# A change to a kernel

A Trainium2 kernel in raw Bass. Each change is traced through the code before it is run; then its result is given, and at the end why.

## The inputs

From the reference program:

~~~python
kernel_name = 'mk_macaron_d1_jaxref_r8_4f28b4'
~~~

The reference program's inputs, by name, type and shape:

~~~text
L0_attn_hidden_states: float32 [4, 512, 512]
L0_attn_Wqkv: float32 [1536, 512]
L0_attn_q_ln_w: float32 [512]
L0_attn_q_ln_b: float32 [512]
L0_attn_k_ln_w: float32 [512]
L0_attn_k_ln_b: float32 [512]
L0_attn_Wout: float32 [512, 512]
L0_ffn_W_gate: float32 [512, 8]
L0_ffn_b_gate: float32 [8]
L0_ffn_W_e: float32 [8, 512, 512]
L0_ffn_b_e: float32 [8, 512]
~~~

## The kernel

This version passes the check below. Parts that the changes do not touch are left out, as marked.

~~~python
import concourse.bass as bass
from concourse import mybir
from contextlib import ExitStack
F32 = mybir.dt.float32
F32R = mybir.dt.float32r
BF16 = mybir.dt.bfloat16
I32 = mybir.dt.int32
U32 = mybir.dt.uint32
ALU = mybir.AluOpType
ACT = mybir.ActivationFunctionType
X_AXIS = mybir.AxisListType.X
P = 128
D = 512
B, SEQ = 4, 512
TOKENS = B * SEQ
TILES = TOKENS // P
QT = SEQ // P
C = D // P
E = 8
H = 32
HD = D // H
HG = 4
NG = B * H // HG
VW = 32
# ... lines 25 to 30 left out
SCORE_ROWS = 3 * HD + BIAS_ROWS
FULL_ROWS = SCORE_ROWS + MAX_ROWS
SLOTS = NG // B
AHEAD = 4
# ... lines 35 to 38 left out
class Chain:
    def __init__(self, engine, sem, base=0, passed=None):
        self.engine, self.sem, self.base, self.n, self.passed = engine, sem, base, 0, passed
# ... lines 42 to 51 left out
        for par in range(2):
# ... lines 53 to 69 left out
class Memory:
    sems = []
    def __init__(self, nc, ctx, prefix):
        self.nc, self.ctx, self.prefix = nc, ctx, prefix
    def sb(self, name, shape, dt=F32):
        return self.ctx.enter_context(self.nc.sbuf_tensor(f"{self.prefix}_{name}", shape, dt))
    def ps(self, name, width=512):
        return self.ctx.enter_context(self.nc.psum_tensor(f"{self.prefix}_{name}", [P, width], F32))
    def sem(self, name):
        sem = self.nc.alloc_semaphore(name=f"{self.prefix}_{name}")
        Memory.sems.append(sem)
        return sem
# ... lines 82 to 89 left out
def rows(dram, t, n=P):
    return dram[bass.ds(t * n, n), :]
def split_matmuls(nc, out, x_hi, x_lo, w_hi, w_lo):
    for c in range(C):
# ... lines 94 to 96 left out
        last = nc.tensor.matmul(out, x_lo[:, s], w_hi(c), start=False, stop=(c == C - 1))
    return last
def make_identity(nc, pool, ident, zeroed, done):
    nc.gpsimd.memset(ident[:, :], 0.0).then_inc(zeroed, 1)
    pool.wait_ge(zeroed, 1)
    nc.gpsimd.affine_select(out=ident[:, :], in_=ident[:, :], compare_op=ALU.not_equal, fill=1.0, base=0,
                            pattern=[[-1, P]], channel_multiplier=1).then_inc(done, 1)
class Stacks:
    def __init__(self, nc, ctx, q_dram, k_dram, bias_dram):
        m = Memory(nc, ctx, "st")
        self.q_dram, self.k_dram, self.bias_dram = q_dram, k_dram, bias_dram
        self.q = [m.sb(f"q{i}", [P, 2, SEQ], F32R) for i in range(AHEAD)]
        self.k = [m.sb(f"k{i}", [P, 2, SEQ], F32R) for i in range(AHEAD)]
        self.ident = m.sb("ident", [P, P])
        self.ident_r = m.sb("ident_r", [P, P], F32R)
        self.masks = [m.sb(f"masks{i}", [P, 5, P], BF16) for i in range(2)]
        self.loaded = [m.sem(f"loaded{i}") for i in range(SLOTS)]
        self.zeroed, self.masks_done, self.swapped = m.sem("zeroed"), m.sem("masks_done"), m.sem("swapped")
# ... lines 115 to 117 left out
        for half, base in self.halves():
# ... lines 119 to 125 left out
        for half, base in self.halves():
# ... lines 127 to 133 left out
def qkv_block(nc, st, x1, w_turned, ln_params, bias_const, q_dram, k_dram, v_dram, bias_dram):
    with ExitStack() as ctx:
# ... lines 136 to 138 left out
        ident, ident_r = st.ident, st.ident_r
        lnp = m.sb("lnp", [P, 4, C])
        x = [m.sb(f"x{i}", [P, D]) for i in range(2)]
        xn = [m.sb(f"xn{i}", [P, D]) for i in range(2)]
# ... lines 143 to 158 left out
        zeroed, ident_done, vals_set = m.sem("zeroed"), m.sem("ident_done"), m.sem("vals_set")
        ident_r_done = m.sem("ident_r_done")
        scaled = m.sem("scaled")
        xn_done, tr_done = m.sem("xn_done"), m.sem("tr_done")
# ... lines 163 to 180 left out
        def _(sp):
# ... lines 182 to 184 left out
            def load_x(t, par):
                sp.wait_ge(xn_done, t - 1)
                sp.dma_start(x[par][:, :], rows(x1, t)).then_inc(x_loaded[par], 16)
            def store_v(t, par):
                sp.wait_ge(clip_done[2], t + 1)
                sp.dma_start(rows(v_dram, t), vals[par][:, :, :].rearrange("p h w -> p (h w)")).then_inc(v_stored[par], 16)
# ... lines 191 to 211 left out
            for half, base in st.halves():
                other = HALF_ROWS - base
                sp.dma_start(st.masks[1][base:base + HALF_ROWS, :, :], st.masks[0][other:other + HALF_ROWS, :, :]).then_inc(st.swapped, 16)
# ... lines 215 to 229 left out
        def _(pool):
            make_identity(nc, pool, ident, zeroed, ident_done)
            for par in range(2):
                nc.gpsimd.memset(vals[par][:, :, HD:VW], 0.0).then_inc(zeroed, 1)
            pool.wait_ge(zeroed, 3)
# ... lines 235 to 237 left out
            nc.gpsimd.memset(masks[:, :, :], 0.0).then_inc(st.zeroed, 1)
            pool.wait_ge(st.zeroed, 1)
            nc.gpsimd.affine_select(out=masks[:, 0, :], in_=masks[:, 0, :], compare_op=ALU.not_equal, fill=1.0, base=0,
                                    pattern=[[-1, P]], channel_multiplier=1).then_inc(st.masks_done, 1)
            nc.gpsimd.affine_select(out=masks[:, 1:3, :], in_=masks[:, 1:3, :], compare_op=ALU.is_ge, fill=NEG, base=0,
                                    pattern=[[0, 2], [-1, P]], channel_multiplier=1).then_inc(st.masks_done, 1)
            nc.gpsimd.affine_select(out=masks[:, 3:5, :], in_=masks[:, 3:5, :], compare_op=ALU.is_ge, fill=NEG, base=0,
                                    pattern=[[0, 2], [1, P]], channel_multiplier=-1).then_inc(st.masks_done, 1)
# ... lines 246 to 253 left out
        def _(pe):
            pe.wait_ge(ident_done, 1)
            def transpose(t, par):
                pe.wait_ge(xn_done, t + 1)
                at_least(pe, lo_done, t - 1)
                for c in range(C):
                    last = nc.tensor.transpose(t_ps[par][:, c * P:(c + 1) * P], xn[par][:, c * P:(c + 1) * P], ident[:, :])
                last.then_inc(tr_done, 1)
# ... lines 262 to 268 left out
            def turn(t, par, s):
                pe.wait_ge(unit_done, 2 * t + s + 1)
                at_least(pe, affine_done, 2 * (t - 1) + s + 1)
                for c in range(C):
                    last = nc.tensor.transpose(s_ps[s][:, c * P:(c + 1) * P], normed[s][par][:, c * P:(c + 1) * P], ident[:, :])
                last.then_inc(turn_done, 1)
# ... lines 275 to 290 left out
        def _(act):
            def weight_hi(s):
                nc.scalar.activation(weight_cols(w_hi, s), weight_cols(w_turned, s), ACT.Copy).then_inc(w_hi_done, 1)
            weight_hi(0)
            weight_hi(1)
            def hi(t, par):
                act.wait_ge(tr_done, t + 1)
                at_least(act, proj_done[2], t - 1)
                nc.scalar.activation(xT_hi[par][:, :], t_ps[par][:, :], ACT.Copy).then_inc(hi_done, 1)
            def affine(t, par, s):
                act.wait_ge(turn_done, 2 * t + s + 1)
                at_least(act, part_lo, 2 * (t - 2) + s + 1)
                for c in range(C):
                    last = nc.scalar.activation(whole[s][par][:, c, :], s_ps[s][:, c * P:(c + 1) * P], ACT.Identity,
                                                bias=lnp[:, 2 * s + 1, c:c + 1], scale=lnp[:, 2 * s, c:c + 1])
                last.then_inc(affine_done, 1)
# ... lines 307 to 323 left out
        def _(dve):
            def norm(t, par):
# ... lines 326 to 328 left out
                layernorm_steps(nc, chain, x[par][:, :], xn[par][:, :], ln).then_inc(xn_done, 1)
# ... lines 330 to 343 left out
            def unit(t, par):
                ahead = not (isinstance(t, int) and t + 2 >= TILES)
                base = QK_LINKS * t - (2 * max(0, t + 2 - TILES) if isinstance(t, int) else 0)
# ... lines 347 to 360 left out
                if ahead:
                    dve.wait_ge(tr_done, t + 1)
                    nc.vector.tensor_scalar(xn[par][:, :], x[par][:, :], mv3[:, 2, 0:1], rstd3[:, 2:3],
                                            ALU.subtract, ALU.mult).then_inc(xn_done, 1)
                at_least(dve, turn_done, 2 * (t - 1))
                for s in range(2):
                    nc.vector.tensor_scalar(normed[s][par][:, :].rearrange("p (c d h) -> p c d h", c=C, h=8),
                                            clipped[s][par][:, :].rearrange("p (c h d) -> p c d h", c=C, h=8), mv3[:, s, 0:1],
                                            rstd3[:, s:s + 1], ALU.subtract, ALU.mult).then_inc(unit_done, 1)
# ... lines 370 to 373 left out
            dve.wait_ge(ident_done, 1)
            nc.vector.tensor_copy(ident_r[:, :], ident[:, :]).then_inc(ident_r_done, 1)
# ... lines 376 to 382 left out
            nc.vector.tensor_scalar(lnp[:, 0:2, :], lnp[:, 0:2, :], HD ** -0.5, None, ALU.mult).then_inc(scaled, 1)
# ... lines 384 to 388 left out
QK_LINKS = 6 + RSQRT_LINKS
# ... lines 390 to 415 left out
def attention_block(nc, st, v_dram, o_dram, w_out, wo_turned):
    with ExitStack() as ctx:
        m = Memory(nc, ctx, "att")
        RING = 4
        st.q += [m.sb(f"q_st{i}", [P, 2, SEQ], F32R) for i in range(AHEAD, SLOTS)]
        st.k += [m.sb(f"k_st{i}", [P, 2, SEQ], F32R) for i in range(AHEAD, SLOTS)]
        q_st, k_st, masks, ident, ident_r, stack_loaded = st.q, st.k, st.masks, st.ident, st.ident_r, st.loaded
# ... lines 423 to 433 left out
        v_loaded = [m.sem(f"v_loaded{i}") for i in range(RING)]
# ... lines 435 to 452 left out
        def _(sp):
# ... lines 454 to 456 left out
            def load_v(n):
                at_least(sp, pv_done, n - RING + 1)
                src_v = v_dram[bass.ds((n // SLOTS) * SEQ, SEQ), bass.ds((n % SLOTS) * (HG * VW), HG * VW)]
                sp.dma_start(v_sb[n % RING][:, :, :], src_v.rearrange("(j p) w -> p j w", p=P)).then_inc(v_loaded[n % RING], 16)
            def max_rows(n):
                sp.wait_ge(m_rows_done, n + 1)
                for half, base in halves():
                    for part_of in range(2):
                        row = base + SCORE_ROWS + part_of
                        src = m_rows[n % 2][4 * part_of + 2 * half:4 * part_of + 2 * half + 2, :]
                        sp.dma_start(q_st[n % SLOTS][row:row + 1, :, :].bitcast(F32), src.bitcast(F32)).then_inc(m_loaded[n % 2], 16)
# ... lines 468 to 490 left out
        def _(pool):
            for n in range(NG):
                pool.wait_ge(comb_done, n + 1)
                at_least(pool, mT_done, n - 1)
                flat = part[n % 2][:, :, :, :].rearrange("p a b s -> p (a b) s")
                nc.gpsimd.tensor_copy(m_parts[n % 2][:, 0, :, :], flat).then_inc(m_hi_done, 1)
# ... lines 497 to 500 left out
        def _(pe):
            pe.wait_ge(st.swapped, 32)
            def mask_unit(banks, where, kind):
                for c in range(2):
                    for half, base in halves():
# ... lines 506 to 508 left out
                        nc.tensor.matmul(blocks_of(banks[half], where), mine[:, 0, :], rhs, start=(c == 0), stop=False,
                                         skip_group_check=True)
            def scores(n, u):
# ... lines 512 to 523 left out
                for pair, i, at in todo:
                    w = (i + 1) * P
                    for half, base in halves():
                        rows_at = slice(base, base + SCORE_ROWS)
                        last = nc.tensor.matmul(banks[half][:, at:at + w], q_st[slot][rows_at, pair, i * P:(i + 1) * P],
                                                k_st[slot][rows_at, pair, 0:w], start=False, stop=True, skip_group_check=True)
                last.then_inc(s_done, 1)
            def turn_max(n):
# ... lines 532 to 534 left out
                for i, seg in enumerate((0, 4, 6, 5)):
                    last = nc.tensor.matmul(bank[0:2 * HG, i * P:(i + 1) * P], m_parts[n % 2][:, :, :, seg], ident_r[:, :],
                                            start=True, stop=True)
                last.then_inc(mT_done, 1)
            def scores_by_key(n, u):
# ... lines 540 to 547 left out
                for pair, j, at in todo:
                    w = SEQ - j * P
                    for half, base in halves():
                        rows_at = slice(base, base + FULL_ROWS)
                        last = nc.tensor.matmul(banks[half][:, at:at + w], k_st[slot][rows_at, pair, j * P:(j + 1) * P],
                                                q_st[slot][rows_at, pair, j * P:SEQ], start=False, stop=True, skip_group_check=True)
                last.then_inc(st_done, 1)
            def values(n, piece):
                j, c0, c1, exps = ((0, 0, 256, 6), (0, 256, 512, 6), (1, 0, 384, 8), (3, 0, 128, 8), (2, 0, 256, 10))[piece]
                pe.wait_ge(exp_done, 2 * T_UNITS * n + exps)
                if piece == 0:
                    pe.wait_ge(v_loaded[n % RING], 16 * (n // RING + 1))
                    at_least(pe, oT_done, n)
                for h in range(HG):
                    col = prob_cols(h // 2, h % 2, j)
                    last = nc.tensor.matmul(pv_ps[VW * h:VW * (h + 1), j * P + c0:j * P + c1], v_sb[n % RING][:, j, VW * h:VW * (h + 1)],
                                            prob[n % 2][:, col + c0:col + c1], start=(piece == 0), stop=True, skip_group_check=True)
                if piece == 4:
                    last.then_inc(pv_done, 1)
            def turn_out(n):
# ... lines 568 to 571 left out
                for i in range(QT):
                    last = nc.tensor.transpose(bank[:, 512 + i * P:512 + (i + 1) * P], oT[n % 2][:, i * P:(i + 1) * P], ident[:, :])
                last.then_inc(turn_done, 1)
# ... lines 575 to 581 left out
            for r in range(C):
                for c in range(C):
                    last = nc.tensor.transpose(wo_banks[r][:, c * P:(c + 1) * P], wo_stage[:, r, c * P:(c + 1) * P], ident[:, :])
                last.then_inc(wo_tr, 1)
# ... lines 586 to 655 left out
        def _(dve):
# ... lines 657 to 672 left out
            def normalise(n):
# ... lines 674 to 681 left out
                nc.vector.tensor_tensor(out, turned[:, :, :, 0:HD], rden[:, :, :, :].to_broadcast([P, QT, HG, HD]),
                                        ALU.mult).then_inc(o_done, 1)
# ... lines 684 to 691 left out
                    combine(n)
WQ_PAIRS = 3 * D // (2 * P)
SLOT_TILES = 2 * TOKENS // P + E - 1
TAB = SLOT_TILES + 1
# ... lines 696 to 703 stand in the diff
        self.row_of = m.sb("row_of", [P, TAB], I32)
        self.expert_of = m.sb("expert_of", [1, TAB], I32)
# ... lines 706 to 711 stand in the diff
    turns = (total - first - 1) // ring
    with engine.Fori(0, turns) as i:
        for k in range(ring):
            step(first + ring * i + k, (first + k) % ring)
# ... lines 716 to 719 left out
def route_block(nc, prefix, ex, x_in, xn_dram, acc, w_gate, b_gate, w_e, b_e, o_dram=None, wo_turned=None, w_qkv=None, w_turned=None):
    proj = o_dram is not None
    with ExitStack() as ctx:
        m = Memory(nc, ctx, prefix)
        w_stage, x = ([ex.bias[:, (2 * k + i) * 2 * D:(2 * k + i + 1) * 2 * D].rearrange("p (c n) -> p c n", c=2)
# ... lines 725 to 732 stand in the diff
        t_ps = [m.ps(f"t_ps{i}") for i in range(2)]
        if w_qkv is not None:
            wq_ps = [m.ps(f"wq_ps{i}") for i in range(4)]
        g_ps = m.ps("g_ps")
        route_ps = m.ps("route_ps")
        if proj:
            wo_hi = m.sb("wo_hi", [P, C, D], F32R)
            wo_lo = m.sb("wo_lo", [P, C, D], F32R)
            o = [m.sb(f"o{i}", [P, D]) for i in range(2)]
            oT_hi = [m.sb(f"oT_hi{i}", [P, C * P], F32R) for i in range(2)]
            oT_lo = [m.sb(f"oT_lo{i}", [P, C * P], F32R) for i in range(2)]
            o_ps = [m.ps(f"o_ps{i}") for i in range(2)]
            y_ps = [m.ps(f"y_ps{i}") for i in range(2)]
        TE = TILES * E
# ... lines 747 to 759 stand in the diff
        before = m.sb("before", [P, P], BF16)
        logits = m.sb("logits", [P, TILES, E])
        eq = m.sb("eq", [P, TILES, E])
        work = m.sb("work", [P, 2 * TE])
# ... lines 764 to 773 left out
        base = m.sb("base", [P, 2, E])
        mixed = m.sb("mixed", [P, E])
        over = m.sb("over", [P, E, TILES])
        n_tiles = m.sb("n_tiles", [P, E])
        ends = m.sb("ends", [P, E])
        begins = m.sb("begins", [P, E])
        slot = m.sb("slot", [P, TILES, 2])
# ... lines 781 to 793 stand in the diff
        w_hi_done, w_lo_done = m.sem("w_hi_done"), m.sem("w_lo_done")
        g_loaded, bias_loaded = m.sem("g_loaded"), m.sem("bias_loaded")
        zeroed, ident_done, const_done = m.sem("zeroed"), m.sem("ident_done"), m.sem("const_done")
        x_loaded = [m.sem(f"x_loaded{i}") for i in range(2)]
        x_stored = [m.sem(f"x_stored{i}") for i in range(2)]
        xn_stored = [m.sem(f"xn_stored{i}") for i in range(2)]
        o_loaded = [m.sem(f"o_loaded{i}") for i in range(2)]
        xn_done, tr_done, copied = (m.sem(n) for n in ("xn_done", "tr_done", "copied"))
        gate_done = m.sem("gate_done")
        o_tr, o_hi, o_lo, y_done, sum_done = (m.sem(n) for n in ("o_tr", "o_hi", "o_lo", "y_done", "sum_done"))
        wq_loaded = [m.sem(f"wq_loaded{i}") for i in range(2)]
# ... lines 805 to 810 stand in the diff
        def pair_rows(dram, u):
            return dram[2 * P * u:2 * P * (u + 1), :].rearrange("(k p) d -> p k d", p=P)
        @block.sync
        def _(sp):
# ... lines 815 to 820 left out
            def load_o(t):
                if t >= 2:
                    sp.wait_ge(o_tr, t - 1)
                sp.dma_start(o[t % 2][:, :], rows(o_dram, t)).then_inc(o_loaded[t % 2], 16)
            def store_x(u):
                sp.wait_ge(sum_done if proj else x_loaded[u % 2], 2 * u + 2 if proj else 16 * (u // 2 + 1))
                sp.dma_start(pair_rows(acc, u), x[u % 2][:, :, :]).then_inc(x_stored[u % 2], 16)
            def store_xn(u):
                sp.wait_ge(xn_done, 2 * u + 2)
                sp.dma_start(pair_rows(xn_dram, u), xn[u % 2][:, :, :]).then_inc(xn_stored[u % 2], 16)
# ... lines 831 to 839 left out
            sp.dma_start(g_raw[:, :, :], w_gate.rearrange("(c p) e -> p c e", p=P)).then_inc(g_loaded, 16)
            sp.dma_start(bg_bc[:, :], b_gate.rearrange("(a e) -> a e", a=1).to_broadcast([P, E])).then_inc(bias_loaded, 16)
# ... lines 842 to 870 left out
            for par in range(2):
                sp.wait_ge(x_stored[par], 16 * (PAIRS // 2))
            sp.wait_ge(xn_done, TILES)
            sp.wait_ge(w_lo_done, TILES)
            sp.dma_start(ex.bias[:, :], b_e.rearrange("(a e) h -> a (e h)", a=1).to_broadcast([P, E * D])).then_inc(ex.bias_loaded, 16)
            sp.wait_ge(bias_loaded, 16)
            for par in range(2):
                sp.wait_ge(xn_stored[par], 16 * (PAIRS // 2))
        @block.gpsimd
        def _(pool):
            make_identity(nc, pool, ident, zeroed, ident_done)
# ... lines 882 to 903 stand in the diff
            pe.wait_ge(g_loaded, 16)
            if proj:
                pe.wait_ge(wo_lo_done, 1)
            def transpose4(bank, source):
                for c in range(C):
                    last = nc.tensor.transpose(bank[:, c * P:(c + 1) * P], source[:, c * P:(c + 1) * P], ident[:, :])
                return last
# ... lines 911 to 919 left out
            def transpose(t):
                pe.wait_ge(xn_done, t + 1)
                at_least(pe, copied, t - 1)
                transpose4(t_ps[t % 2], xn[t // 2 % 2][:, t % 2, :]).then_inc(tr_done, 1)
            def gate(t):
                pe.wait_ge(copied, t + 1)
                for c in range(C):
                    last = nc.tensor.matmul(g_ps[:, t * E:(t + 1) * E], xT[t % 2][:, c * P:(c + 1) * P], g_raw[:, c, :],
                                            start=(c == 0), stop=(c == C - 1))
                last.then_inc(gate_done, 1)
# ... lines 930 to 932 left out
            for u in range(PAIRS + 2):
# ... lines 934 to 936 left out
                if proj and u < PAIRS:
                    for t in (2 * u, 2 * u + 1):
                        out_proj(t)
                        if u + 1 < PAIRS:
                            o_transpose(t + 2)
                if 1 <= u <= PAIRS:
# ... lines 943 to 946 left out
                for k in range(2):
                    at_least(pe, wq_out, 2 * n + k - 3)
                    transpose4(wq_ps[(2 * n + k) % 4], w_stage[n % 2][:, k, :]).then_inc(wq_tr, 1)
# ... lines 950 to 973 stand in the diff
        @block.scalar
        def _(act):
            if proj:
                nc.scalar.activation(wo_hi[:, :, :], wo_turned[:, :, :], ACT.Copy).then_inc(wo_hi_done, 1)
# ... lines 978 to 981 left out
            def copy(t):
                act.wait_ge(tr_done, t + 1)
                at_least(act, gate_done, t - 1)
                nc.scalar.activation(xT[t % 2][:, :], t_ps[t % 2][:, :], ACT.Copy).then_inc(copied, 1)
            def weights(n):
                act.wait_ge(w_loaded[n % 2], 16 * (n // 2 + 1))
                nc.scalar.activation(ex.w_hi[:, 2 * n:2 * n + 2, :], w_stage[n % 2][:, :, :], ACT.Copy).then_inc(w_hi_done, 1)
# ... lines 989 to 1009 left out
        def _(dve):
# ... lines 1011 to 1018 left out
            def add_x(t):
                row = x[t // 2 % 2][:, t % 2, :]
                dve.wait_ge(y_done, t + 1)
                nc.vector.tensor_tensor(row, y_ps[t % 2][:, :], row, ALU.add).then_inc(sum_done, 1)
# ... lines 1023 to 1030 left out
            for u in range(PAIRS):
# ... lines 1032 to 1038 left out
                if proj:
                    add_x(2 * u + 1)
                    if u + 1 < PAIRS:
# ... lines 1042 to 1046 left out
                if u >= 2:
                    dve.wait_ge(tr_done, 2 * u - 2)
                    dve.wait_ge(xn_stored[p], 16 * (u // 2))
                for k in range(2):
# ... lines 1051 to 1057 stand in the diff
            chain(nc.vector.tensor_tensor(logits[:, :, :], g_ps[:, 0:TE].rearrange("p (t e) -> p t e", e=E),
                                          bg_bc[:, :].rearrange("p (a e) -> p a e", a=1).to_broadcast(three), ALU.add))
            for k, source in enumerate((logits, rest)):
                chain(nc.vector.tensor_reduce(best[:, :, 0], source[:, :, :], X_AXIS, ALU.max))
                chain(nc.vector.tensor_tensor(eq[:, :, :], source[:, :, :], best[:, :, :].to_broadcast(three), ALU.is_equal))
                chain(nc.vector.scalar_tensor_tensor(val[:, :, :], eq[:, :, :], -100.0, n_expert[:, :, :], ALU.mult, ALU.add))
                chain(nc.vector.tensor_reduce(low[:, :, 0], val[:, :, :], X_AXIS, ALU.min))
                chain(nc.vector.tensor_tensor(pick[k][:, :, :], val[:, :, :], low[:, :, :].to_broadcast(three), ALU.is_equal))
                if k == 0:
                    chain(nc.vector.scalar_tensor_tensor(rest[:, :, :], pick[0][:, :, :], NEG, logits[:, :, :], ALU.mult, ALU.add))
            chain(nc.vector.tensor_tensor(picked[:, :, :], pick[0][:, :, :], pick[1][:, :, :], ALU.add))
            chain(nc.vector.scalar_tensor_tensor(val[:, :, :], picked[:, :, :], -100.0, n_expert[:, :, :], ALU.mult, ALU.add))
# ... lines 1070 to 1080 left out
            chain(nc.vector.tensor_scalar(base[:, 0, :], begins[:, :], float(P), None, ALU.mult))
            chain(nc.vector.tensor_tensor(base[:, 1, :], base[:, 0, :], totals[:, 0, :], ALU.add))
            four = [P, TILES, 2 * E]
            flat = "p t k e -> p t (k e)"
            chain(nc.vector.tensor_tensor(slot_e[:, :, :, :].rearrange(flat),
                                          base[:, :, :].rearrange("p (a k) e -> p a (k e)", a=1).to_broadcast(four),
                                          rank_ps.rearrange("p (t n) -> p t n", n=2 * E), ALU.add))
            chain(nc.vector.tensor_tensor(slot_e[:, :, :, :].rearrange(flat), slot_e[:, :, :, :].rearrange(flat),
                                          pair[:, :, :, :].rearrange(flat), ALU.mult))
            chain(nc.vector.tensor_reduce(slot[:, :, :].rearrange("p t k -> p (t k)"),
                                          slot_e[:, :, :, :].rearrange("p t k e -> p (t k) e"), X_AXIS, ALU.add))
# ... lines 1092 to 1114 stand in the diff
                                          n_tile[0:1, :].rearrange("p (s a) -> p s a", a=1).to_broadcast([1, TAB, E]), ALU.is_equal))
# ... lines 1116 to 1149 stand in the diff
        @block.gpsimd
        def _(pool):
# ... lines 1152 to 1169 stand in the diff
                pool.wait_ge(y_done, s + 1)
                if s >= 2:
                    pool.wait_ge(added[(s - 2) % RING], 16 * ((s - 2) // RING + 2))
                if s >= 1:
                    turns = (s - 1) // RING + 1
                    before = pool.value_load(ex.before_of[0:1, s:s + 1], min_val=16 * turns, max_val=16 * turns + 16)
                    pool.wait_ge(added[(s - 1) % RING], before)
                    pool.sem_inc(passed, 1)
                nc.gpsimd.indirect_dma_start(out=acc[:, :], out_offset=bass.IndirectOffsetOnAxis(ap=ex.row_of[:, s:s + 1], axis=0),
                                             in_=y[s % RING], in_offset=None, compute_op=ALU.add,
                                             bounds_check=TOKENS - 1, oob_is_err=False).then_inc(added[s % RING], 16)
            for r in range(RING):
# ... lines 1182 to 1188 stand in the diff
                for c in range(C):
                    last = nc.tensor.transpose(t_ps[r % 2][:, c * P:(c + 1) * P], xg[r][:, c * P:(c + 1) * P], ident[:, :])
                last.then_inc(tr_done, 1)
            transpose(0, 0)
            def step(s, r):
                if not known(s, N - 1):
                    transpose(s + 1, (r + 1) % RING)
                expert = pe.value_load(ex.expert_of[0:1, bass.ds(s, 1)], min_val=0, max_val=E - 1)
                pe.wait_ge(lo_done, s + 1)
                at_least(pe, zb_done, s - 1)
                split_matmuls(nc, z_ps[r % 2][:, :], xT_hi[r % 2], xT_lo[r % 2],
                              lambda c: ex.w_hi[:, bass.ds(expert * C + c, 1), :].rearrange("p a n -> p (a n)"),
                              lambda c: ex.w_lo[:, bass.ds(expert * C + c, 1), :].rearrange("p a n -> p (a n)")).then_inc(z_done, 1)
            ring_loop(pe, step, N, RING, FIRST)
        @block.scalar
        def _(act):
            def hi(s, r):
                act.wait_ge(tr_done, s + 1)
# ... lines 1207 to 1216 left out
        def _(dve):
# ... lines 1218 to 1222 left out
            dve.wait_ge(ex.bias_loaded, 16)
            def step(s, r):
# ... lines 1225 to 1228 left out
                if not (isinstance(s, int) and s < RING):
                    dve.wait_ge(added[r], 16 * (s // RING) + 16)
                nc.vector.tensor_tensor(y[r], z_ps[r % 2][:, :], ex.bias[:, bass.ds(expert * D, D)],
                                        ALU.add).then_inc(zb_done, 1)
            ring_loop(dve, step, N, RING, FIRST)
def macaron(nc, x, w_qkv, q_w, q_b, k_w, k_b, w_out, w_gate, b_gate, w_e, b_e, bias_const, out):
    def scratch(name, shape):
        return nc.dram_tensor(name, shape, F32, kind="Internal").ap()
    acc1 = scratch("acc1", [TOKENS, D])
    acc2 = out.rearrange("b s d -> (b s) d")
    xn = scratch("xn", [TOKENS, D])
    q_dram, k_dram = scratch("q_parts", [NG * P, SEQ]), scratch("k_parts", [NG * P, SEQ])
    v_dram, o_dram = scratch("v_vals", [TOKENS, H * VW]), scratch("o_vals", [TOKENS, D])
    bias_dram = scratch("bias_rows", [2, BIAS_ROWS + MAX_ROWS, H, SEQ])
    flat = x.rearrange("b s d -> (b s) d")
    Memory.sems = []
    with ExitStack() as whole:
        wo_turned = Memory(nc, whole, "wo").sb("turned", [P, C, D])
        with ExitStack() as outer:
# ... lines 1248 to 1261 stand in the diff
    import numpy as np
    step = np.arange(1, H + 1, dtype=np.float32) * (8.0 / H)
    slope = (1.0 / np.power(2.0, step)).astype(np.float32)
    hi = (slope.view(np.uint32) & np.uint32(0xFFFFF000)).view(np.float32)
# ... lines 1266 to 1294 left out
~~~

## The check

Each version is built for the chip and then run in the instruction-level simulator with its race detector on. The run must end, and the outputs must be finite and agree with the reference within bounds. A version can fail by a data race, a semaphore race, a deadlock, NaN or inf, wrong values, a read of memory that it has not written, or a refusal by the build. The simulator fills memory that was never written with NaN and refuses most reads of bytes that still belong to an earlier tile.

## Change 1, to the kernel above

~~~diff
--- before.py
+++ after.py
@@ -696,8 +696,13 @@
 ADD_RING = 6
 RING_TURNS = TAB // ADD_RING + 1
 class Experts:
-    def __init__(self, nc, ctx, prefix):
+    def __init__(self, nc, ctx, prefix, rows=None):
         m = Memory(nc, ctx, prefix)
+        self.rows = m.sb("rows", [P, C, D]) if rows is None else rows
+        self.ident = m.sb("ident", [P, P])
+        self.prime = m.sb("prime", [1, ADD_RING * 16])
+        self.gathered = [m.sem(f"gathered{i}") for i in range(ADD_RING)]
+        self.added = [m.sem(f"added{i}") for i in range(ADD_RING)]
         self.w_hi = m.sb("w_hi", [P, E * C, D], F32R)
         self.w_lo = m.sb("w_lo", [P, E * C, D], F32R)
         self.token_of = m.sb("token_of", [P, TAB], I32)
@@ -706,6 +711,10 @@
         self.before_of = m.sb("before_of", [1, TAB], I32)
         self.bias = m.sb("bias", [P, E * D])
         self.bias_loaded = m.sem("bias_loaded")
+    def gather(self, nc, xn_dram, s, xg):
+        nc.gpsimd.indirect_dma_start(out=xg, out_offset=None, in_=xn_dram[:, :],
+                                     in_offset=bass.IndirectOffsetOnAxis(ap=self.token_of[:, s:s + 1], axis=0)
+                                     ).then_inc(self.gathered[s % ADD_RING], 16)
 def ring_loop(engine, step, total, ring, first):
     for t in range(first):
         step(t, t % ring)
@@ -725,8 +734,8 @@
                        for i in range(2)] for k in range(2))
         g_raw = m.sb("g_raw", [P, C, E])
         bg_bc = m.sb("bg_bc", [P, E])
-        ident = m.sb("ident", [P, P])
-        xn = [wo_turned[:, 2 * i:2 * i + 2, :] if proj else m.sb(f"xn{i}", [P, 2, D])[:, :, :] for i in range(2)]
+        ident = ex.ident
+        xn = [ex.rows[:, 2 * i:2 * i + 2, :] for i in range(2)]
         xT = [m.sb(f"xT{i}", [P, C * P]) for i in range(2)]
         stats, mv = m.sb("stats", [P, 2, 6]), m.sb("mv", [P, 2, 2])
         rstd, tmp_a, tmp_b = (m.sb(n, [P, 2]) for n in ("rstd", "tmp_a", "tmp_b"))
@@ -747,13 +756,16 @@
         TE2 = 2 * TE
         rank_ps, total_ps = route_ps[:, 0:TE2], route_ps[:, TE2:TE2 + 2 * E]
         id_ps = route_ps[:, TE2 + 2 * E:TE2 + 2 * E + 3 * TAB]
-        COL_RING = 4
+        COLS = 8
+        at_col = [room.bitcast(BF16).rearrange("p (c n) -> p c n", n=COLS) for room in
+                  ([o[0][:, :], o[1][:, :], xT[0][:, :], xT[1][:, :]] if proj else [wo_turned[:, c, :] for c in range(C)])]
         n_expert = m.sb("n_expert", [P, TILES, E])
         n_full = m.sb("n_full", [P, E, TILES])
-        n_col = m.sb("n_col", [P, P], BF16)
+        n_col = m.sb("n_col", [P, P, COLS], BF16)
         n_tile = m.sb("n_tile", [P, TAB], BF16)
         n_token_tile = m.sb("n_token_tile", [P, 2 * TILES], BF16)
-        n_part = m.sb("n_part", [P, 1])
+        n_token_row = m.sb("n_token_row", [P, 2 * TILES], BF16)
+        n_none = m.sb("n_none", [P, 1])
         n_ring = m.sb("n_ring", [P, 1 + RING_TURNS * ADD_RING])
         ones8 = m.sb("ones8", [P, E])
         ones_bf = m.sb("ones_bf", [P, P], BF16)
@@ -781,13 +793,12 @@
         slot_i = m.sb("slot_i", [P, 2 * TILES], I32)
         slot_hi_i = m.sb("slot_hi_i", [P, 2 * TILES], I32)
         slot_lo_i = m.sb("slot_lo_i", [P, 2 * TILES], I32)
-        slot_hi = m.sb("slot_hi", [P, 2 * TILES, 1], BF16)
-        slot_lo = m.sb("slot_lo", [P, 2 * TILES])
-        at_col = m.sb("at_col", [P, COL_RING, P], BF16)
-        at_tile = m.sb("at_tile", [P, 2 * TILES, 3, TAB], BF16)
+        slot_hi = m.sb("slot_hi", [P, 2 * TILES], BF16)
+        slot_lo = m.sb("slot_lo", [P, 2 * TILES], BF16)
+        at_tile = m.sb("at_tile", [P, 3, TAB, 2 * TILES], BF16)
         found = m.sb("found", [P, 3, TAB])
         empty = m.sb("empty", [P, TAB])
-        past = m.sb("past", [1, TAB, E])
+        past = m.sb("past", [1, TAB, E])[:, :, :] if proj else xT[0][0:1, 0:TAB * E].rearrange("p (s e) -> p s e", e=E)
         exp_f = m.sb("exp_f", [1, TAB, 1])
         begin_f = m.sb("begin_f", [1, TAB, 1])
         w_loaded = [m.sem(f"w_loaded{i}") for i in range(2)]
@@ -805,6 +816,7 @@
         wq_tr, wq_out = m.sem("wq_tr"), m.sem("wq_out")
         ln_chain, chain_sem = m.sem("ln_chain"), m.sem("chain")
         picked_done, rank_done, onehot_done, ids_done = (m.sem(n) for n in ("picked_done", "rank_done", "onehot_done", "ids_done"))
+        token_done = m.sem("token_done")
         wo_hi_done, wo_lo_done = m.sem("wo_hi_done"), m.sem("wo_lo_done")
         block = ctx.enter_context(nc.Block())
         PAIRS = TILES // 2
@@ -882,22 +894,36 @@
             small = dict(base=0, allow_small_or_imprecise_dtypes=True)
             nc.gpsimd.iota(n_expert[:, :, :], [[0, TILES], [1, E]], channel_multiplier=0, **small).then_inc(const_done, 1)
             nc.gpsimd.iota(n_full[:, :, :], [[0, E], [P, TILES]], channel_multiplier=0, **small).then_inc(const_done, 1)
-            nc.gpsimd.iota(n_col[:, :], [[1, P]], channel_multiplier=0, **small).then_inc(const_done, 1)
+            nc.gpsimd.iota(n_col[:, :, :], [[1, P], [0, COLS]], channel_multiplier=0, **small).then_inc(const_done, 1)
+            nc.gpsimd.iota(at_tile[:, 1, :, :], [[1, TAB], [0, 2 * TILES]], channel_multiplier=0, **small).then_inc(const_done, 1)
             nc.gpsimd.iota(n_tile[:, :], [[1, TAB]], channel_multiplier=0, **small).then_inc(const_done, 1)
             nc.gpsimd.iota(n_token_tile[:, :], [[1, TILES], [0, 2]], channel_multiplier=0, **small).then_inc(const_done, 1)
-            nc.gpsimd.iota(n_part[:, :], [[0, 1]], channel_multiplier=1, **small).then_inc(const_done, 1)
+            nc.gpsimd.iota(n_token_row[:, :], [[0, 2 * TILES]], channel_multiplier=1, **small).then_inc(const_done, 1)
+            nc.gpsimd.iota(n_none[:, :], [[0, 1]], base=TOKENS, channel_multiplier=1,
+                           allow_small_or_imprecise_dtypes=True).then_inc(const_done, 1)
             nc.gpsimd.iota(n_ring[:, 1:], [[16, RING_TURNS], [0, ADD_RING]], base=16, channel_multiplier=0,
                            allow_small_or_imprecise_dtypes=True).then_inc(const_done, 1)
             nc.gpsimd.memset(n_ring[:, 0:1], 0.0).then_inc(const_done, 1)
             nc.gpsimd.memset(ones8[:, :], 1.0).then_inc(const_done, 1)
             nc.gpsimd.memset(ones_bf[:, :], 1.0).then_inc(const_done, 1)
-            pool.wait_ge(const_done, 10)
+            pool.wait_ge(const_done, 12)
             nc.gpsimd.affine_select(out=before[:, :], in_=ones_bf[:, :], compare_op=ALU.is_gt, fill=0.0, base=0,
                                     pattern=[[1, P]], channel_multiplier=-1).then_inc(const_done, 1)
+            pool.wait_ge(ident_done, 1)
+            for r in range(ADD_RING):
+                nc.gpsimd.dma_start(ex.prime[0:1, r * 16:(r + 1) * 16], ident[0:1, 0:16]).then_inc(ex.added[r], 16)
+            for r in range(ADD_RING):
+                pool.wait_ge(ex.added[r], 16)
             for n in range(TILES):
                 pool.wait_ge(w_hi_done, n + 1)
                 nc.gpsimd.tensor_tensor(ex.w_lo[:, 2 * n:2 * n + 2, :], w_stage[n % 2][:, :, :],
                                         ex.w_hi[:, 2 * n:2 * n + 2, :].bitcast(F32), ALU.subtract).then_inc(w_lo_done, 1)
+            pool.wait_ge(tr_done, TILES)
+            for par in range(2):
+                pool.wait_ge(xn_stored[par], 16 * (PAIRS // 2))
+            pool.wait_ge(token_done, 1)
+            for s in range(C):
+                ex.gather(nc, xn_dram, s, ex.rows[:, s, :])
         @block.tensor
         def _(pe):
             pe.wait_ge(ident_done, 1)
@@ -950,24 +976,24 @@
             if w_qkv is not None:
                 turn_wq(0)
                 turn_wq(1)
-            pe.wait_ge(const_done, 11)
+            pe.wait_ge(const_done, 13)
             pe.wait_ge(picked_done, 1)
             both = pair[:, :, :, :].rearrange("p t k e -> p (t k e)")
             nc.tensor.matmul(rank_ps, before[:, :], both, start=True, stop=False, skip_group_check=True)
+            nc.tensor.matmul(total_ps, ones_bf[:, :], both[:, 0:2 * E], start=False, stop=False, skip_group_check=True)
             for s in range(1, TILES):
-                last = nc.tensor.matmul(rank_ps[:, s * 2 * E:TE2], ones_bf[:, :], both[:, 0:TE2 - s * 2 * E], start=False,
-                                        stop=(s == TILES - 1), skip_group_check=True)
-            for s in range(TILES):
-                last = nc.tensor.matmul(total_ps, ones_bf[:, :], both[:, s * 2 * E:(s + 1) * 2 * E],
-                                        start=(s == 0), stop=(s == TILES - 1))
+                last = nc.tensor.matmul(route_ps[:, s * 2 * E:TE2 + 2 * E], ones_bf[:, :], both[:, 0:TE2 - (s - 1) * 2 * E],
+                                        start=False, stop=(s == TILES - 1), skip_group_check=True)
             last.then_inc(rank_done, 1)
             if w_qkv is not None:
                 turn_wq(2)
                 turn_wq(3)
             for n in range(2 * TILES):
-                pe.wait_ge(onehot_done, n + 1)
-                nc.tensor.matmul(id_ps, at_col[:, n % COL_RING, :], at_tile[:, n, :, :].rearrange("p a s -> p (a s)"),
-                                 start=(n == 0), stop=(n == 2 * TILES - 1)).then_inc(ids_done, 1)
+                if n % COLS == 0:
+                    pe.wait_ge(onehot_done, n // COLS + 1)
+                last = nc.tensor.matmul(id_ps, at_col[n // COLS][:, :, n % COLS],
+                                        at_tile[:, :, :, n].rearrange("p a s -> p (a s)"), start=(n == 0), stop=(n == 2 * TILES - 1))
+            last.then_inc(ids_done, 1)
             if w_qkv is not None:
                 turn_wq(4)
                 turn_wq(5)
@@ -1051,7 +1077,7 @@
                     nc.vector.tensor_scalar(xn[p][:, k, :], x[p][:, k, :], mv[:, k, 0:1], rstd[:, k:k + 1],
                                             ALU.subtract, ALU.mult).then_inc(xn_done, 1)
             chain = Chain(dve, chain_sem)
-            dve.wait_ge(const_done, 11)
+            dve.wait_ge(const_done, 13)
             dve.wait_ge(bias_loaded, 16)
             dve.wait_ge(gate_done, TILES)
             three = [P, TILES, E]
@@ -1092,23 +1118,28 @@
             chain(nc.vector.tensor_copy(slot_i[:, :], slot[:, :, :].rearrange("p t k -> p (t k)")))
             chain(nc.vector.tensor_scalar(slot_hi_i[:, :], slot_i[:, :], 7, None, ALU.arith_shift_right))
             chain(nc.vector.tensor_scalar(slot_lo_i[:, :], slot_i[:, :], P - 1, None, ALU.bitwise_and))
-            chain(nc.vector.tensor_copy(slot_hi[:, :, 0], slot_hi_i[:, :]))
+            chain(nc.vector.tensor_copy(slot_hi[:, :], slot_hi_i[:, :]))
             chain(nc.vector.tensor_copy(slot_lo[:, :], slot_lo_i[:, :]))
-            every = [P, 2 * TILES, TAB]
-            chain(nc.vector.tensor_tensor(at_tile[:, :, 0, :], slot_hi[:, :, :].to_broadcast(every),
-                                          n_tile[:, :].rearrange("p (a s) -> p a s", a=1).to_broadcast(every), ALU.is_equal))
-            chain(nc.vector.tensor_scalar(at_tile[:, :, 1, :], at_tile[:, :, 0, :], n_part[:, :], None, ALU.mult))
-            chain(nc.vector.tensor_tensor(at_tile[:, :, 2, :], at_tile[:, :, 0, :],
-                                          n_token_tile[:, :].rearrange("p (n a) -> p n a", a=1).to_broadcast(every), ALU.mult))
-            for n in range(2 * TILES):
-                if n >= COL_RING:
-                    dve.wait_ge(ids_done, n - COL_RING + 1)
-                nc.vector.tensor_scalar(at_col[:, n % COL_RING, :], n_col[:, :], slot_lo[:, n:n + 1], None,
-                                        ALU.is_equal).then_inc(onehot_done, 1)
+            def by_choice(row, n):
+                return row.rearrange("p (a n) -> p a n", a=1).to_broadcast([P, n, row.shape[-1]])
+            chain(nc.vector.tensor_tensor(at_tile[:, 0, :, :], at_tile[:, 1, :, :], by_choice(slot_hi[:, :], TAB), ALU.is_equal))
+            chain(nc.vector.tensor_tensor(at_tile[:, 1, :, :], at_tile[:, 0, :, :], by_choice(n_token_row[:, :], TAB), ALU.mult))
+            chain(nc.vector.tensor_tensor(at_tile[:, 2, :, :], at_tile[:, 0, :, :], by_choice(n_token_tile[:, :], TAB), ALU.mult))
+            for j in range(2 * TILES // COLS):
+                nc.vector.tensor_tensor(at_col[j], n_col[:, :, :],
+                                        by_choice(slot_lo[:, j * COLS:(j + 1) * COLS], P), ALU.is_equal).then_inc(onehot_done, 1)
             chain(nc.vector.tensor_tensor(past[:, :, :], ends[0:1, :].rearrange("p (a e) -> p a e", a=1).to_broadcast([1, TAB, E]),
                                           n_tile[0:1, :].rearrange("p (s a) -> p s a", a=1).to_broadcast([1, TAB, E]), ALU.is_le))
             chain(nc.vector.tensor_reduce(exp_f[:, :, 0], past[:, :, :], X_AXIS, ALU.add))
             chain(nc.vector.tensor_scalar(ex.expert_of[:, :], exp_f[:, :, 0], float(E - 1), None, ALU.min))
+            ids = id_ps.rearrange("p (a s) -> p a s", a=3)
+            dve.wait_ge(ids_done, 1)
+            chain(nc.vector.tensor_copy(found[:, :, :], ids))
+            nc.vector.scalar_tensor_tensor(ex.token_of[:, :], found[:, 2, :], float(P), found[:, 1, :],
+                                           ALU.mult, ALU.add).then_inc(token_done, 1)
+            chain(nc.vector.scalar_tensor_tensor(found[:, 1, :], found[:, 2, :], float(P), found[:, 1, :], ALU.mult, ALU.add))
+            chain(nc.vector.tensor_scalar(empty[:, :], found[:, 0, :], -1.0, 1.0, ALU.mult, ALU.add))
+            chain(nc.vector.scalar_tensor_tensor(ex.row_of[:, :], empty[:, :], n_none[:, :], found[:, 1, :], ALU.mult, ALU.add))
             chain(nc.vector.tensor_scalar(mixed[0:1, :], totals[0:1, 0, :], float(P), float(2 * TAB), ALU.is_ge, ALU.mult))
             chain(nc.vector.tensor_tensor(mixed[0:1, :], mixed[0:1, :], begins[0:1, :], ALU.add))
             chain(nc.vector.tensor_tensor(past[:, :, :], mixed[0:1, :].rearrange("p (a e) -> p a e", a=1).to_broadcast([1, TAB, E]),
@@ -1116,34 +1147,23 @@
             chain(nc.vector.tensor_reduce(begin_f[:, :, 0], past[:, :, :], X_AXIS, ALU.max))
             chain(nc.vector.scalar_tensor_tensor(ex.before_of[:, :], begin_f[:, :, 0], 16.0, n_ring[0:1, 0:TAB],
                                                  ALU.mult, ALU.add))
-            dve.wait_ge(ids_done, 2 * TILES)
-            chain(nc.vector.tensor_copy(found[:, :, :], id_ps.rearrange("p (a s) -> p a s", a=3)))
-            chain(nc.vector.scalar_tensor_tensor(found[:, 1, :], found[:, 2, :], float(P), found[:, 1, :], ALU.mult, ALU.add))
-            chain(nc.vector.tensor_copy(ex.token_of[:, :], found[:, 1, :]))
-            chain(nc.vector.tensor_scalar(empty[:, :], found[:, 0, :], -1.0, 1.0, ALU.mult, ALU.add))
-            chain(nc.vector.tensor_scalar(found[:, 2, :], empty[:, :], n_part[:, :], None, ALU.mult))
-            chain(nc.vector.scalar_tensor_tensor(found[:, 1, :], empty[:, :], float(TOKENS), found[:, 1, :], ALU.mult, ALU.add))
-            chain(nc.vector.tensor_tensor(ex.row_of[:, :], found[:, 1, :], found[:, 2, :], ALU.add))
 def expert_block(nc, prefix, ex, xn_dram, acc, spare=None):
     with ExitStack() as ctx:
         m = Memory(nc, ctx, prefix)
         RING = ADD_RING
         AHEAD = RING - 1
-        ident = m.sb("ident", [P, P])
-        xg = [m.sb(f"xg{i}", [P, D]) for i in range(RING)]
+        ident = ex.ident
+        xg = [ex.rows[:, i, :] if i < C else m.sb(f"xg{i}", [P, D])[:, :] for i in range(RING)]
         xT_hi = [m.sb(f"xT_hi{i}", [P, C * P], F32R) for i in range(2)]
         xT_lo = [m.sb(f"xT_lo{i}", [P, C * P], F32R) for i in range(2)]
         y = [m.sb(f"y{i}", [P, D])[:, :] for i in range(RING if spare is None else RING - 1)]
         y += [] if spare is None else [spare]
         t_ps = [m.ps(f"t_ps{i}") for i in range(2)]
         z_ps = [m.ps(f"z_ps{i}") for i in range(2)]
-        zeroed, ident_done = m.sem("zeroed"), m.sem("ident_done")
-        gathered = [m.sem(f"gathered{i}") for i in range(RING)]
-        added = [m.sem(f"added{i}") for i in range(RING)]
+        gathered, added = ex.gathered, ex.added
         tr_done, hi_done, lo_done, z_done, zb_done, y_done = (
             m.sem(n) for n in ("tr_done", "hi_done", "lo_done", "z_done", "zb_done", "y_done"))
         passed = m.sem("passed")
-        prime = m.sb("prime", [1, RING * 16])
         block = ctx.enter_context(nc.Block())
         N = SLOT_TILES
         FIRST = RING
@@ -1152,18 +1172,9 @@
             def gather(s):
                 if s >= RING:
                     pool.wait_ge(tr_done, s - RING + 1)
-                nc.gpsimd.indirect_dma_start(out=xg[s % RING][:, :], out_offset=None, in_=xn_dram[:, :],
-                                             in_offset=bass.IndirectOffsetOnAxis(ap=ex.token_of[:, s:s + 1], axis=0)
-                                             ).then_inc(gathered[s % RING], 16)
-            gather(0)
-            make_identity(nc, pool, ident, zeroed, ident_done)
-            for s in range(1, AHEAD):
+                ex.gather(nc, xn_dram, s, xg[s % RING])
+            for s in range(C, AHEAD):
                 gather(s)
-            pool.wait_ge(ident_done, 1)
-            for r in range(RING):
-                nc.gpsimd.dma_start(prime[0:1, r * 16:(r + 1) * 16], ident[0:1, 0:16]).then_inc(added[r], 16)
-            for r in range(RING):
-                pool.wait_ge(added[r], 16)
             for s in range(N):
                 if s + AHEAD < N:
                     gather(s + AHEAD)
@@ -1182,7 +1193,6 @@
                 pool.wait_ge(added[r], 16 * ((N - 1 - r) // RING + 2))
         @block.tensor
         def _(pe):
-            pe.wait_ge(ident_done, 1)
             def transpose(s, r):
                 pe.wait_ge(gathered[r], 16 * (s // RING + 1))
                 at_least(pe, lo_done, s - 1)
@@ -1248,14 +1258,14 @@
             w_turned = Memory(nc, outer, "wt").sb("w_turned", [P, C, 3 * D])
             with ExitStack() as ctx:
                 ex = Experts(nc, ctx, "ex1")
-                route_block(nc, "route1", ex, flat, xn, acc1, w_gate, b_gate, w_e, b_e, w_qkv=w_qkv, w_turned=w_turned)
+                route_block(nc, "route1", ex, flat, xn, acc1, w_gate, b_gate, w_e, b_e, None, wo_turned, w_qkv, w_turned)
                 expert_block(nc, "exp1", ex, xn, acc1, wo_turned[:, 0, :])
             clear_semaphores(nc)
             st = Stacks(nc, outer, q_dram, k_dram, bias_dram)
             qkv_block(nc, st, acc1, w_turned, (q_w, q_b, k_w, k_b), bias_const, q_dram, k_dram, v_dram, bias_dram)
             attention_block(nc, st, v_dram, o_dram, w_out, wo_turned)
         with ExitStack() as ctx:
-            ex = Experts(nc, ctx, "ex2")
+            ex = Experts(nc, ctx, "ex2", wo_turned)
             route_block(nc, "route2", ex, acc1, xn, acc2, w_gate, b_gate, w_e, b_e, o_dram, wo_turned)
             expert_block(nc, "exp2", ex, xn, acc2)
 def bias_rows():
~~~

### Trace

1. Hunks in order.
- `Experts` gains `rows`, `ident`, `prime`, `gathered`, `added` and a `gather` method.
- In the route block, `ident` and `xn` become views of `ex`, and `at_col` becomes four views over `o`/`xT` (route2) or `wo_turned` (route1). `n_col` becomes [P,P,8], `n_token_row`, `n_none` and `token_done` are new, `at_tile` is now [P,3,TAB,32], and `past` aliases `xT[0]` in route1.
- Pool: two more constants, the priming, and four early gathers.
- PE: rank and total are merged, and the id matmuls wait per group of eight.
- DVE: wait 13, one-hots by eights, ids read earlier.
- Expert block: identity, priming and the first gathers removed, `xg[0..3]` in `ex.rows`.
- `macaron` passes `wo_turned` to both routes.

2. Sizes. TOKENS=2048, TILES=16, PAIRS=8, SLOT_TILES=32+7=39, TAB=40, ADD_RING=6. In `route_ps` rank takes columns 0..255, total 256..271 and ids 272..391, all inside one 512-column bank.

3. Do the constant counts agree? The increments before the wait are n_expert, n_full, n_col, at_tile, n_tile, n_token_tile, n_token_row, n_none, the n_ring iota, the n_ring memset, ones8, ones_bf: twelve, matching `pool.wait_ge(const_done, 12)`. `before` makes thirteen, which PE and DVE wait for. The bf16 iotas hold at most 127, exact.

4. Merged rank and total. The first matmul has start=True on columns 0..255. As the Trainium skill's PSUM page states, this clears the bits of the whole bank on the written quadrants, and it sets those of 0..255. The total matmul with start=False finds 256..271 clear and overwrites with block 0. Trip s=1 writes columns 16..271 (256 wide) from `both[:, 0:256]`; s=8 writes 128..271 (144) from 0..143; s=15 writes 240..271 (32) from 0..31. Rank block t receives blocks t-1 down to 0. The total block at index 16 receives block 16-s, thus 15 down to 1, plus block 0. The sums are right and the widths match.

5. Could id matmul n=0, with start=True, spoil rank or meet a DVE read in that bank? Only bits are cleared, not data. PE first waits `onehot_done` 1, which comes after the chained DVE instruction that reads `rank_ps`. DVE reads `id_ps` after `ids_done`, raised by the last matmul. No overlap is visible; the lines that copy totals are left out.

6. The at_col views. 512 fp32 become 1024 bf16, seen as [P,128,8]; four views serve 32 choices. n=0 waits 1, n=8 waits 2, n=24 waits 4, and four one-hots are issued. The stationary operand is `at_col[n // COLS][:, :, n % COLS]`, 128 columns with step 8. The moving operand merges a (step 1280) and s (step 32): 40*32=1280, so 120 columns match `id_ps`. Both have partitions in dim 0 and are bf16 in SBUF. The bitcast changes element size; the printed code only shows same-size ones elsewhere, so the view rests on the builder rescaling the last dim.

7. Are the borrowed bytes free? In route2, `o` is read by PE transposes and `xT` by gate matmuls. DVE passes `gate_done` 16 first. The last gate follows the out-projection work in PE order, and the tensor engine page states that matmuls complete in program order. In route1, `wo_turned` has no earlier user in the printed code, and each one-hot writes its whole view before PE reads it. `past` over `xT[0]` needs 320 of 512 words and comes after the same gate wait; route1 has no at_col there. These borrowings close.

8. at_tile. Plane 1 starts as the tile number along TAB. Plane 0 is its equality with `slot_hi`; plane 1 is then overwritten with plane 0 times partition; plane 2 takes token tile. Each goes through `chain`, as the old in-place steps did. The iota into plane 1 is covered by `const_done` 13. Broadcast shapes are [P,40,32] and [P,128,8]. At most one choice fills a slot, so the sums are exact.

9. Row numbers. `token_of` = 128*tile + partition. `row_of` = empty*(2048+p) + token, where token is 0 in an empty slot. The old sum gave the same, and `bounds_check=TOKENS - 1` drops it.

10. Does the unchained `token_of` instruction clash with the next one? It reads `found[:, 1, :]`, and the next chained instruction overwrites that row with no wait between. This is a write after a read on one engine. The VectorE page calls the engine strict FIFO and says a next op does not start until the pipe empties; its measured hazard is read after write, where the writer has not landed. Here the earlier op likely consumes its input before the later one writes. The new `found[:, 1, :]` is chained before row_of reads it. This is the least padded pair in the change.

11. Early gathers. They overwrite `ex.rows`, which held xn. Readers of xn: PE transposes, covered by `pool.wait_ge(tr_done, TILES)`, and the stores, covered by `xn_stored[par]` 64 each (four pairs of 16). The same stores finish `xn_dram`, the source. Indices come after `token_done`. In route2 the rows are `wo_turned`; PE waits `wo_lo_done` before any transpose, so its older readers precede xn as before.

12. Can pool's wait be circular? token_done needs ids_done, hence PE, and onehot_done, hence DVE. The PE `turn_wq` calls between depend on loads on lines left out; the printed bias load on SP needs `w_lo_done` 16, which pool finishes before its new waits. Priming needs only pool's own identity and DMAs. No cycle is seen.

13. Expert block. PE waits `gathered[r]` 16*(s//6+1): s=0..3 come from the route block, `range(C, AHEAD)` gives s=4, and the loop's s=0 gives gather 5. Gather 6 waits tr_done 1 and reuses row 0. `added` starts at 16 after priming; DVE at s=6 waits 32, which is prime plus add 0. Pool waited on every prime before reuse. The removed `ident_done` wait is covered, since PE passed it in the route block. In exp1 the spare `y[5]` lies on `at_col[0]`, whose PE reads ended before `token_done`.

14. Space, by difference. Route1: rows +8192, xn -8192, ident equal, prime +384, n_col +1792, n_token_row +64, slot_lo -64, at_col -1024, past -1280: -128 bytes. Route2: +1152. Against route1, route2 lacks w_turned and rows (32768) and adds wo_hi, wo_lo, o, oT and past (29952), so on printed buffers it stays 2816 below route1. The expert block trades four xg for rows. Semaphores do not grow: `token_done` comes, `zeroed` and `ident_done` of the expert block go.

15. Weighing. No fault was followed to a failure. The riskiest new access is the gather into `ex.rows` during the route block, closed by the `tr_done`, `xn_stored` and `token_done` waits ahead of it. The remaining doubts are the size-changing bitcast and the write-after-read on `found`. The forecast is that the version passes.

Verdict before the run: it passes the check (chance of passing: 80 in 100).

### Result

The version passed the check. It also gave the right result on a Trainium2 chip.

## Why change 1 passed

A near version was refused by the build:

~~~text
AssertionError: ran out of SBUF while allocating tensor route1_past (dt.float32[1, 40, 8]); need 1280B, have 896B (base=228448, top=229344)
  line 1301, in kernel: macaron(nc, *args)
  line 1260, in macaron: route_block(nc, "route1", ex, flat, xn, acc1, w_gate, b_gate, w_e, b_e, None, wo_turned, w_qkv, w_turned)
  line 800, in route_block: past = m.sb("past", [1, TAB, E])
  line 75, in sb: return self.ctx.enter_context(self.nc.sbuf_tensor(f"{self.prefix}_{name}", shape, dt))
~~~

From that version to this one (the hunks that bear on the fault; 4 others are left out):

~~~diff
--- before.py
+++ after.py
@@ -798,5 +799,5 @@
         found = m.sb("found", [P, 3, TAB])
         empty = m.sb("empty", [P, TAB])
-        past = m.sb("past", [1, TAB, E])
+        past = m.sb("past", [1, TAB, E])[:, :, :] if proj else xT[0][0:1, 0:TAB * E].rearrange("p (s e) -> p s e", e=E)
         exp_f = m.sb("exp_f", [1, TAB, 1])
         begin_f = m.sb("begin_f", [1, TAB, 1])
~~~

Space in route1 is where this change could most easily have broken, because several buffers grow. By the printed shapes, route1 gains `prime` 384 bytes, `n_col` 1792 and `n_token_row` 64. It gives back 64 in `slot_lo` and 1024 in the old `at_col`. `rows` replaces `xn` at 8192 each. The net growth is 1152 bytes per partition before `past` is counted.

The near version still allocated `past = m.sb("past", [1, TAB, E])`. The message shows 1280 bytes needed and 896 left, a shortfall of 384. The SBUF rule that decides it comes from the message; although the tensor has one partition, its 1280 bytes come out of the per-partition limit.

In the passing version, route1 takes `xT[0][0:1, 0:TAB * E]` instead. That allocates nothing, so the growth becomes -128. `exp_f` and `begin_f` then need 160 bytes each out of 896, which leaves 576 if nothing is padded.

The borrowing must also be safe. `past` needs 320 of the 512 words of `xT[0]`. Their last printed readers are the gate matmuls, and DVE passes `dve.wait_ge(gate_done, TILES)` before writing. Route1's `at_col` lies in `wo_turned`, so it does not overlap. Route2 keeps a real `past`, since its `at_col` uses both `xT` buffers.

The trace in hindsight. The forecast was right. Steps 7 and 14 decided it: the gate wait protects the borrowed `xT[0]`, and the route1 difference recounts to -128 bytes, +1152 without the alias. Step 14 formed no total, so it missed that 896 bytes remained at that point.

Step 10 is false in "The VectorE page calls the engine strict FIFO": the TensorE and PSUM pages say that. It also drops the VectorE page's qualification that a next op that is not held starts earlier.

Step 6 guessed that the builder rescales the bitcast's last dim; the build and the right chip result settle that. The chip result shows no harm from step 10's pair but does not prove its order. Steps 5 and 12 rested partly on left-out lines.

To carry over. When a change enlarges constants in a nearly full SBUF, total the bytes per partition, one-partition tensors included. For each buffer turned into a view to make room, find the wait that follows the last reader of the borrowed bytes.
